# A change to a kernel

A Trainium2 kernel in raw Bass. Each change is traced through the code before it is run; then its result is given, and at the end why.

## The inputs

From the reference program:

~~~python
kernel_name = 'mk_decoder_preln_d1_seqx_r4_0e44dd'
~~~

The reference program's inputs, by name, type and shape:

~~~text
x: float32 [4, 512, 256]
ctx_768: float32 [4, 512, 192]
L0_attn_Wq: float32 [256, 256]
L0_attn_Wk: float32 [256, 256]
L0_attn_Wv: float32 [256, 256]
L0_attn_Wo: float32 [256, 256]
L0_attn_bo: float32 [256]
L0_xattn_Wq: float32 [256, 256]
L0_xattn_bq: float32 [256]
L0_xattn_Wkv: float32 [192, 512]
L0_xattn_bkv: float32 [512]
L0_xattn_Wo: float32 [256, 256]
L0_xattn_bo: float32 [256]
L0_ffn_gate_weight: float32 [8, 256]
L0_ffn_ln_gamma: float32 [256]
L0_ffn_ln_beta: float32 [256]
L0_ffn_wi: float32 [8, 256, 1024]
L0_ffn_wo: float32 [8, 1024, 256]
L0_ffn_conf_w1: float32 [128, 256]
L0_ffn_conf_b1: float32 [128]
L0_ffn_conf_w2: float32 [1, 128]
L0_ffn_conf_b2: float32 [1]
L0_ffn_comp_w: float32 [1, 256]
L0_ffn_comp_b: float32 [1]
~~~

## The kernel

This version passes the check below. Parts that the changes do not touch are left out, as marked.

~~~python
from contextlib import ExitStack
import concourse.bass as bass
from concourse import mybir
P = 128
F32 = mybir.dt.float32
F32R = mybir.dt.float32r
BF16 = mybir.dt.bfloat16
I32 = mybir.dt.int32
ALU = mybir.AluOpType
ACT = mybir.ActivationFunctionType
AX_X = mybir.AxisListType.X
B, S, D = 4, 512, 256
DC = 192
H, HD = 16, 16
E, I, CAP = 8, 1024, 512
N_TOK = B * S
T = S // P
C = D // P
CK = DC // 2
G, GH = 4, 4
# ... lines 21 to 32 left out
C_ALL = C_SIN + T * HD
SEGMENTS = [(0, 0), (0, 1), (0, 2), (1, 0), (0, 3), (1, 1), (1, 2), (1, 3)]
# ... lines 35 to 37 left out
JOBS = [(a, b, g) for a, b in SEGMENTS for g in range(G)]
SLOTS_OF_JOB = T * GH
AT_MAX, AT_MAX_MOVE, AT_MAX_SEND = 19, 20, 21
AT_EXP, AT_PV = 27, 31
AT_OT = AT_PV + SLOTS_OF_JOB + 2
AT_NORM = AT_OT
N_SLOTS = SLOTS_OF_JOB * (len(JOBS) - 1) + AT_NORM + 2
N_S, N_E = 3, 2
PARTS_OF = {"lnx": 6, "lny": 6, "fin": 7, "xT": 2, "qk": 4, "v": 2, "rT": 5, "kc": 3, "vc": 2, "oT": 2, "o": 2, "yT": 2,
            "qc": 3, "tT": 2, "logit": 1, "rank": 1}
AHEAD = [(f, n) for f in (("lnx", 0), ("xT", 0), ("qk", 0), ("rT", 0), ("v", 0)) for n in range(PARTS_OF[f[0]])]
FILL = {}
def add_fills():
    def put(step, slot, f, every=1):
        for n in range(PARTS_OF[f[0]]):
            FILL.setdefault(min(step * SLOTS_OF_JOB + slot + n * every, N_SLOTS - 1), []).append((f, n))
    for s in range(len(SEGMENTS) + 1):
        at = G * s
        if s + 1 < len(SEGMENTS):
            a, b = SEGMENTS[s + 1]
            if a == 0:
                put(at, 4, ("lnx", b))
                put(at, 11, ("xT", b), 2)
# ... lines 61 to 63 left out
            else:
                put(at, 2, ("lny", b))
                put(at, 10, ("yT", b), 2)
# ... lines 67 to 69 left out
        if s > 0:
# ... lines 71 to 73 left out
            if a == 1:
                put(at + 2, 14, ("fin", b))
                put(at + 3, 8, ("tT", b), 2)
# ... lines 77 to 80 left out
NO_BANK = ("lnx", "lny", "fin")
S_USES = ([(h, tiles) for h in range(GH) for tiles in ((3,), (0, 2), (1,))],
          [(h, (q,)) for h in range(GH) for q in range(T)])
def at_slot(slot, stage):
    j, n = divmod(slot - stage, SLOTS_OF_JOB)
    return (JOBS[j], n) if 0 <= j < len(JOBS) else (None, n)
# ... lines 87 to 89 left out
def scores_at(slot):
    j, n = at_slot(slot, 0)
    return [(j, k) for k in range(n * len(S_USES[j[0]]) // SLOTS_OF_JOB, (n + 1) * len(S_USES[j[0]]) // SLOTS_OF_JOB)] if j else []
# ... lines 93 to 95 left out
def walk():
    for f, n in AHEAD:
        yield ("fill", f, n)
    for slot in range(N_SLOTS):
        yield ("slot", slot)
        for f, n in FILL.get(slot, ()):
            yield ("fill", f, n)
class Counts:
    def __init__(self):
        self.ring, self.score, self.exp, self.split, self.norm, self.bias = {}, {}, {}, {}, {}, {}
        self.norms = []
        for w in walk():
            if w[0] == "fill":
                _, f, n = w
                if f[0] in NO_BANK:
                    if n == 0:
                        self.norm[f] = len(self.norm)
                        self.norms.append(f)
                        if f[0] != "fin":
                            self.bias[f] = len(self.bias)
                elif f[0] not in SPLIT_KINDS:
                    self.ring[f + (n,)] = len(self.ring)
                elif n < PARTS_OF[f[0]] - 1:
                    self.ring[f + (n,)] = len(self.ring)
                    self.split[f + (n,)] = len(self.split)
            else:
                slot = w[1]
                for use in scores_at(slot):
                    self.score[use] = len(self.score)
                j, n = at_slot(slot, AT_EXP)
                if j:
                    self.exp[j, n] = len(self.exp)
                if job_at(slot, AT_MAX):
# ... lines 129 to 135 stand in the diff
    ydram = nc.dram_tensor("ydram", [SLOTS, D], F32, kind="Internal")
    resid = nc.dram_tensor("resid", [B, S, D], F32, kind="Internal")
    with ExitStack() as stack:
        def sb(name, shape, dt=F32):
            return stack.enter_context(nc.sbuf_tensor(name, shape, dt))
        def sem(name):
            return stack.enter_context(nc.semaphore(name))
        def two(name):
            return [sem(name + "0"), sem(name + "1")]
        cst = sb("cst", [P, C_ALL])
        cosT = cst[:, C_COS:C_COS + T * HD].rearrange("p (t d) -> p t d", t=T)
        sinT = cst[:, C_SIN:C_SIN + T * HD].rearrange("p (t d) -> p t d", t=T)
        identf = cst[:, 0:P]
        cstb = sb("cstb", [P, 4 * P], BF16)
        prefb, maskqb, maskkb, identb = (cstb[:, n * P:(n + 1) * P] for n in range(4))
        onesb = sb("onesb", [P, P], BF16)
        with ExitStack() as early:
            def sbw(name, shape, dt=F32):
                return early.enter_context(nc.sbuf_tensor(name, shape, dt))
            wqkv_sb = sbw("wqkv_sb", [P, C, 3 * D])
            awo_sb = sbw("wo_sb", [P, C, D])
            xwq_sb = sbw("xwq_sb", [P, C, D])
            xwkv_sb = sbw("xwkv_sb", [CK, 2, 2 * D])
            ctx_sb = sbw("ctx_sb", [CK, 2, S])
            rs = sbw("rs", [P, 2, 2 * D])
            parts = sbw("parts", [P, NPB, 3, S], BF16)
        w_raw = sb("w_raw", [P, 2, 2 * C * I])
# ... lines 163 to 168 stand in the diff
        gate_sb = sb("gate_sb", [P, C, E])
        xn = [sb("xn0", [P, T, D]), sb("xn1", [P, T, D])]
        tok = sb("tok", [P, T, D])
        xnT = sb("xnT", [P, C, S])
        att = sb("att", [P, T, D])
        attT = sb("attT", [P, C, S])
        pv_sb = sb("pv_sb", [P, S])
        rem32 = sb("rem32", [P, 2, S])
        rsum = sb("rsum", [P, 2, T, GH])
        mx = sb("mx", [P, 2, GH, T])
        nmx = sb("nmx", [P, 2, 2, GH * T], BF16)
# ... lines 180 to 197 left out
        gidx = sb("gidx", [P, B, T], I32)
        wtok = sb("wtok", [P, B, T])
        with ExitStack() as attention:
# ... lines 201 to 206 left out
            xb = [sba(f"xb{n}", [P, T, D]) for n in range(B)]
# ... lines 208 to 226 left out
        yg, rg = (k[:, :, :].rearrange("p h s -> p (h s)").bitcast(F32).rearrange("p (n d) -> p n d", n=B * T) for k in kst)
# ... lines 228 to 231 left out
        ps = stack.enter_context(nc.psum_tensor("ps", [P, 8, S], F32))
        s_bank = [ps[:, n, :] for n in range(N_S)]
# ... lines 234 to 236 left out
        d_cst, d_w, d_ctx, d_out, d_zero = (sem(n) for n in ("d_cst", "d_w", "d_ctx", "d_out", "d_zero"))
        d_wqkv = sem("d_wqkv")
        d_x = [sem(f"d_x{n}") for n in range(B)]
# ... lines 240 to 251 left out
        s_full, s_free = sem("s_full"), sem("s_free")
# ... lines 253 to 256 left out
        res_ready, d_res = sem("res_ready"), [sem(f"d_res{b}") for b in range(B)]
        tokg_ready, tok_ready = sem("tokg_ready"), sem("tok_ready")
        ez_ready, oh_ready = sem("ez_ready"), sem("oh_ready")
        idx_ready, d_scat = sem("idx_ready"), sem("d_scat")
# ... lines 261 to 282 left out
        def part(f, n, level):
            k_side = f[0] == "kc" or f[0] == "rT" and n % 2 == 1
            return parts[:, cnt.split[f + (n,)] % NPB, PLACE_OF["k" if k_side else "q"][level], :]
        def full(eng, name):
            n = cnt.ring[name]
            eng.wait_ge(ring_full[n % 2], n // 2 + 1)
        def bank(name):
            return r_bank[cnt.ring[name] % 2]
        def filled(ins, name):
            ins.then_inc(ring_full[cnt.ring[name] % 2], 1)
        def moved(eng, *names):
            for n in (0, 1):
                wait(eng, ring_moved[n], max([cnt.ring[name] // 2 + 1 for name in names if cnt.ring[name] % 2 == n], default=0))
        def ring_uses(n):
            return (len(cnt.ring) + 1 - n) // 2
        def moves(ins, name):
            ins.then_inc(ring_moved[cnt.ring[name] % 2], 1)
# ... lines 300 to 305 left out
        def _(sp):
# ... lines 307 to 312 left out
            def load_wi(e, par):
                sp.dma_start(w_raw[:, par, 0:C * I], wi[e]).then_inc(d_wi[par], 16)
            def load_wo(e, par):
                sp.dma_start(w_raw[:, par, C * I:2 * C * I], wo_e[e]).then_inc(d_wo[par], 16)
# ... lines 317 to 327 left out
            def stack_first(k):
                sp.wait_ge(d_spill[k], 16)
                stack_heads(k, spilled[k][1][0], d_first, 0, GH)
            def spill_part(f, n):
                k = cnt.split[f + (n,)]
                sp.wait_ge(lo_ready, k + 1)
                if k == NPB:
                    sp.wait_ge(d_first, 2 * 16 * (1 + len(Q_PLACES)))
                if k >= NPB:
                    sp.wait_ge(*sent[k - NPB])
                sp.dma_start(spill[k % NPB], parts[:, k % NPB, :, :]).then_inc(d_spill[k % NPB], 16)
# ... lines 339 to 344 stand in the diff
                kind, b = f[0:2]
                if kind in SPLIT_KINDS and n > 0:
                    spill_part(f, n - 1)
                if f == ("vc", B - 1) and n == 1:
                    full(sp, ("vc", B - 1, 1))
                    sp.wait_ge(rot_ready, B * T)
                    for par in range(2):
                        load_wi(par, par)
                        load_wo(par, par)
# ... lines 354 to 362 stand in the diff
            load_rows(0)
            sp.dma_start(cst[:, :], consts).then_inc(d_cst, 16)
            sp.dma_start(wqkv_sb[:, :, :], wqkv.rearrange("(c p) n -> p c n", p=P)).then_inc(d_wqkv, 16)
            sp.dma_start(cstb[:, :], constb.bitcast(BF16)).then_inc(d_cst, 16)
            sp.dma_start(junk[:, :], consts[:, C_JUNK:C_JUNK + T]).then_inc(d_cst, 16)
            load_rows(1)
            for k in kst:
                sp.dma_start(k[SROWS:XROWS, :, :].rearrange("p h s -> p (h s)"), ones.bitcast(BF16)).then_inc(d_ones, 16)
            for dst, src in ((wo_sb[0], wo), (xwq_sb, xwq), (wo_sb[1], xwo), (gate_sb, gateT)):
                sp.dma_start(dst[:, :, :], src.rearrange("(c p) n -> p c n", p=P)).then_inc(d_w, 16)
# ... lines 373 to 378 stand in the diff
                load_rows(b)
            for f, n in AHEAD:
                fill(f, n)
                if f[0] == "rT" and n in (1, 2):
                    stack_first(n - 1)
                if f[0] == "rT" and n == 2:
                    for k in range(2):
                        stk, done = spilled[0][1][0:2]
                        stack_heads(k, stk, done, GH, 2 * GH)
                        sent[k] = (done, stack_full(0, 0))
                        spilled.pop(0)
                if f[0] == "rT" and n > 2:
                    stack_next()
            for slot in range(N_SLOTS):
                j = job_at(slot, AT_MAX_SEND + 3)
                if j and (spilled or JOBS.index(j) < E):
                    sp.wait_ge(d_max[PAR[j[0], j[1]]][j[2]], max_rows_sent(j))
                    while spilled:
                        stack_next()
                if j and JOBS.index(j) < E:
                    clear_slots(JOBS.index(j))
                for f, n in FILL.get(slot, ()):
                    fill(f, n)
            def load_slots(e, par):
                sp.dma_start(dsp[:, par, :, :], disp[bass.ds(e * CAP, CAP), :].rearrange("(t p) d -> p t d", p=P)).then_inc(d_dsp[par], 16)
            for n in (0, 1):
                sp.wait_ge(ring_full[n], ring_uses(n))
# ... lines 406 to 411 stand in the diff
                for par in range(2):
                    sp.wait_ge(wi_lo_ready, u * 4 + par * 2 + 2)
                    load_wi((u * 2 + (par + 2)) % E, par)
                    sp.wait_ge(wo_lo_ready, u * 4 + par * 2 + 2)
                    load_wo((u * 2 + (par + 2)) % E, par)
                    sp.wait_ge(t_full, u * (2 * C) + (par + 2) * C)
                    load_slots((u * 2 + (par + 3)) % E, 1 - par)
                    wait_credit(sp, y_free, u * 4 + 2 * par + 2)
                    sp.dma_start(ydram[bass.ds(u * (2 * CAP) + par * CAP, CAP), :].rearrange("(t p) d -> p t d", p=P),
                                 yb[:, par, :, :]).then_inc(d_y[par], 16)
# ... lines 422 to 427 stand in the diff
                sp.dma_start(out[b].rearrange("(t p) d -> p t d", p=P), rg[:, 4 * b:4 * b + 4, :]).then_inc(d_out, 16)
            sp.wait_ge(d_out, 16 * B)
            for par in range(2):
                sp.wait_ge(d_wi[par], 8 * E + 16)
                sp.wait_ge(d_wo[par], 8 * E + 16)
                sp.wait_ge(d_dsp[par], 8 * E + (32, 16)[par])
        @block.gpsimd
        def _(pool):
            pool.memset(onesb[:, :], 1.0).then_inc(c_ready, 1)
            pool.memset(count[:, :], 0.0).then_inc(c_ready, 1)
            pool.memset(tok[:, :, :], 0.0).then_inc(z_ready, 1)
            for p in range(2):
                pool.memset(v_rows(p, 0, T)[:, :, :, HD:VS], 1.0).then_inc(v_ready, 1)
                pool.memset(V[p][:, :, H * VS:VW], 1.0).then_inc(v_ready, 1)
# ... lines 442 to 451 stand in the diff
                    add_bias(0, b)
                if f == ("v", 0) and n == 1:
                    add_bias(0, 0)
                if kind == "lny" and n == 5:
                    add_bias(1, b)
                if kind == "qk":
                    moved(pool, f + (n,))
                    pool.tensor_tensor(rot[:, n, :], rot[:, n, :], rs[:, n % 2, :], ALU.add).then_inc(rot_ready, 1)
                if kind in SPLIT_KINDS and n > 0:
                    k = cnt.split[f + (n - 1,)]
                    pool.wait_ge(mid_ready, k + 1)
                    pool.tensor_tensor(part(f, n - 1, 2), rem32[:, k % 2, :], part(f, n - 1, 1), ALU.subtract).then_inc(lo_ready, 1)
                if f == ("fin", B - 1) and n == 0:
# ... lines 465 to 482 stand in the diff
            for par in range(2):
                wait_credit(pool, d_y[par], 8 * E)
            for n in range(16):
                pool.indirect_dma_start(yg[:, n, :], None, ydram[:, :],
                                        bass.IndirectOffsetOnAxis(ap=gidx[:, n // T, n % T:n % T + 1], axis=0)).then_inc(d_yg[n], 16)
        @block.scalar
        def _(act):
            def move(name, dst, func=ACT.Copy, src=None, **kw):
                full(act, name)
                moves(act.activation(dst, bank(name) if src is None else src, func, **kw), name)
            def exp(j, m):
                kt, h = divmod(m, GH)
                q0 = kt * P if j[0] == 0 else 0
                n = cnt.exp[j, m]
                act.wait_ge(e_full, n + 1)
                act.activation(prob[:, kt, h, q0:S], e_bank[n % N_E][:, q0:S], ACT.Exp, scale=SCALE).then_inc(e_done, 1)
# ... lines 499 to 505 stand in the diff
                    full(act, f + (n,))
                    if bias is None:
                        ins = act.activation(part(f, n, 0), bank(f + (n,)), ACT.Copy)
                    else:
                        ins = act.activation(part(f, n, 0), bank(f + (n,)), ACT.Identity, bias=bias[:, n:n + 1])
                    ins.then_inc(hi_ready, 1)
                if n > 0:
                    k = cnt.split[f + (n - 1,)]
                    moved(act, f + (n - 1,))
                    act.activation(part(f, n - 1, 1), rem32[:, k % 2, :], ACT.Copy).then_inc(mid_ready, 1)
            def weights_high(par, n):
                q = slice(n * I, (n + 1) * I)
                act.activation(w_hi[:, par, q], w_raw[:, par, q], ACT.Copy).then_inc(w_hi_ready, 1)
            def max_job(j):
                a, b, g = j
                k = JOBS.index(j)
                moved(act, ("max", j))
                for part in range(2):
                    act.dma_start(qst[PAR[a, b]][SROWS + part:SROWS + part + 1, GH * g:GH * g + GH, :].rearrange("p h (t c) -> p (h t) c", c=P),
                                 mrow[16 * part:16 * part + 16, k % 2, :]).then_inc(d_max[PAR[a, b]][g], 16)
            def fill(f, n):
                kind, b = f[0:2]
                if f == ("fin", B - 1) and n == 0:
                    act.wait_ge(pv_full, len(JOBS))
                    act.wait_ge(d_wi[0], 16)
# ... lines 531 to 538 stand in the diff
                    name = f + (n,)
                    move(name, v_rows(PAR[0, b], 2 * n, 2 * n + 2)[:, :, :, 0:HD], src=bank(name).rearrange("p (t h d) -> p t h d", t=2, h=H))
                if kind in SPLIT_KINDS:
                    split(f, n)
                if kind == "logit":
                    moved(act, f + (0,))
                    act.activation(ez[:, :, :], z[:, :, :], ACT.Exp).then_inc(ez_ready, 1)
            for w in walk():
                if w[0] == "fill":
                    fill(*w[1:])
                else:
                    slot = w[1]
                    if job_at(slot, AT_PV + SLOTS_OF_JOB):
                        j = job_at(slot, AT_PV + SLOTS_OF_JOB)
                        act.wait_ge(pv_full, JOBS.index(j) + 1)
                        if JOBS.index(j) > 0:
                            full(act, ("ot", JOBS[JOBS.index(j) - 1]))
                        act.activation(pv_sb[:, :], pv_bank, ACT.Copy).then_inc(pv_moved, 1)
                    j, n = at_slot(slot, AT_EXP)
                    if j:
                        exp(j, n)
                    if job_at(slot, AT_MAX_SEND):
                        max_job(job_at(slot, AT_MAX_SEND))
            def slots_high(par):
# ... lines 563 to 568 stand in the diff
                for par in range(2):
                    def hidden(width):
                        for n in range(IC):
                            act.wait_ge(h_full, u * (2 * IC) + par * IC + n + 1)
                            act.activation(h_hi[:, n, 0:width], ps[:, 2 + n % 4, 0:width], ACT.Gelu).then_inc(h_hi_ready, 1)
                            act.activation(h_all[:, n, 0:width], ps[:, 2 + n % 4, 0:width], ACT.Gelu).then_inc(h_free, 1)
                            if n in (1, 2):
                                act.wait_ge(d_wi[1 - par], (u + par) * 16 + 16)
                                weights_high(1 - par, n - 1)
                            if n in (3, 4):
                                act.wait_ge(d_wo[1 - par], (u + par) * 16 + 16)
                                weights_high(1 - par, n - 1)
# ... lines 581 to 585 left out
        def _(pe):
            def take(name, *reads):
                for n in (0, 1):
                    counts = [cnt.ring[r] // 2 + 1 for r in reads if cnt.ring[r] % 2 == n]
                    counts += [cnt.ring[name] // 2] * (cnt.ring[name] % 2 == n)
                    wait(pe, ring_moved[n], max(counts, default=0))
                return bank(name)
            def turn(name, src, ready=None, value=None, reads=()):
                dst = take(name, *reads)
                for t in range(T):
                    if ready is not None:
                        pe.wait_ge(ready, value + t + 1)
                    mm = pe.transpose(dst[:, t * P:(t + 1) * P], src(t), identf)
                filled(mm, name)
# ... lines 600 to 603 left out
            def score(j, n):
# ... lines 605 to 608 left out
                k = cnt.score[j, n]
                wait(pe, s_free, k - N_S + 1)
                dst, o = s_bank[k % N_S], 0
                for qt in tiles:
# ... lines 613 to 615 left out
                    if a == 0:
                        mm = pe.matmul(dst[:, o + w - P:o + w], identb, maskqb, start=False, stop=True, skip_group_check=True)
                    o += w
                mm.then_inc(s_full, 1)
            def score_T(j, m):
# ... lines 621 to 623 left out
                n = cnt.exp[j, m]
# ... lines 625 to 632 left out
                if a == 0:
                    mm = pe.matmul(dst[:, q0:q0 + P], identb, maskkb, start=False, stop=True, skip_group_check=True)
                mm.then_inc(e_full, 1)
            def values(j, m):
                a, b, g = j
                kt, hh = divmod(m, GH)
                if m == 0:
                    wait(pe, pv_moved, JOBS.index(j))
                    if g == 0:
                        moved(pe, *(((("v", b, n) if a == 0 else ("vc", b, n)) for n in range(2))))
                if hh == 0:
                    pe.wait_ge(e_done, cnt.exp[j, m + GH - 1] + 1)
                q0 = kt * P if a == 0 else 0
                mm = pe.matmul(pv_bank[32 * hh:32 * hh + 32, q0:S], V[PAR[a, b]][:, kt, VS * (GH * g + hh):VS * (GH * g + hh) + 2 * HD], prob[:, kt, hh, q0:S],
                               start=(kt == 0), stop=True, skip_group_check=True)
                if m == SLOTS_OF_JOB - 1:
                    mm.then_inc(pv_full, 1)
            def turn_max(j):
                name = ("max", j)
                k = JOBS.index(j)
# ... lines 653 to 659 stand in the diff
                        pe.wait_ge(d_first, 2 * 16 * (1 + len(Q_PLACES)))
                    if n == 0 and (g % 2 == 0 and j != JOBS[0] or j == JOBS[1]):
                        for d in (d_q, d_k):
                            pe.wait_ge(d[PAR[a, b]][g // 2], stack_full(a, b))
                    score(j, n)
                for j, m in values_at(slot):
                    values(j, m)
                j, m = at_slot(slot, AT_EXP)
                if j:
                    score_T(j, m)
                if job_at(slot, AT_MAX):
                    turn_max(job_at(slot, AT_MAX))
                if job_at(slot, AT_OT):
                    j = job_at(slot, AT_OT)
                    pe.wait_ge(pv_moved, JOBS.index(j) + 1)
# ... lines 675 to 685 stand in the diff
                    pe.wait_ge(d_wqkv, 16)
                    dst = take(f + (n,), ("xT", b, 0), ("xT", b, 1))
                    filled(product(dst, C, lambda c: xnT[:, c, n * P:(n + 1) * P], lambda c: wqkv_sb[:, c, 0:2 * D]), f + (n,))
                if kind == "rT" and n < 4:
                    j = (0, 2, 1, 3)[n]
# ... lines 691 to 697 stand in the diff
                    dst = take(f + (n,), ("yT", b, 0), ("yT", b, 1))
                    filled(product(dst, C, lambda c: xwq_sb[:, c, n * P:(n + 1) * P], lambda c: xnT[:, c, :]), f + (n,))
                if kind in ("v", "vc", "o"):
                    chunks, lhs, rhs, reads = {
                        "v": (C, xnT, wqkv_sb[:, :, 2 * D:3 * D], ()),
                        "vc": (2, ctx_sb, xwkv_sb[:, :, D:2 * D], ()),
                        "o": (C, attT, wo_sb[f[-1] % 2], (("oT",) + f[1:] + (0,), ("oT",) + f[1:] + (1,))),
                    }[kind]
                    dst = take(f + (n,), *reads)
                    for i in range(2):
                        t = 2 * n + i
                        mm = product(dst[:, i * D:(i + 1) * D], chunks, lambda c: lhs[:, c, t * P:(t + 1) * P], lambda c: rhs[:, c, :])
                    filled(mm, f + (n,))
                if kind == "logit":
                    dst = take(f + (0,), ("tT", b, 0), ("tT", b, 1))
                    for t in range(T):
                        mm = product(dst[:, t * E:(t + 1) * E], C, lambda c: xnT[:, c, t * P:(t + 1) * P], lambda c: gate_sb[:, c, :])
# ... lines 715 to 729 left out
            pe.wait_ge(c_ready, 2)
            for w in walk():
                if w[0] == "fill":
                    fill(*w[1:])
                else:
                    slot_work(w[1])
            def turn_slots(par, loads, used):
                pe.wait_ge(d_dsp[par], loads)
                for c in range(C):
                    if used is not None:
                        pe.wait_ge(t_free, used + c)
# ... lines 741 to 747 stand in the diff
                pe.wait_ge(ring_moved[n], ring_uses(n))
            def product3(dst, chunks, lhsT_hi, lhsT_lo, rhs_hi, rhs_lo):
                k = 0
                for c in range(chunks):
                    for lhsT, rhs in ((lhsT_hi, rhs_hi), (lhsT_hi, rhs_lo), (lhsT_lo, rhs_hi)):
                        k += 1
                        mm = pe.matmul(dst, lhsT(c), rhs(c), start=(k == 1), stop=(k == 3 * chunks))
                return mm
            pe.wait_ge(count_ready, 1)
            with pe.Fori(0, E // 2) as u:
                for par in range(2):
# ... lines 759 to 790 left out
        def _(dve):
# ... lines 792 to 796 left out
            def rsqrt_start(twice):
                k = slice(0, 2 if twice else 1)
                v, guess, dst = var2[:, k, :], guess2[:, k, :], rstd2[:, k, :]
                link(dve.tensor_scalar(var2[:, 0, :], mv[:, :, 1], EPS, None, ALU.add))
                if twice:
                    link(dve.scalar_tensor_tensor(out=var2[:, 1, :], in0=var2[:, 0, :], scalar=EPS, in1=mv[:, :, 1],
                                                  op0=ALU.mult, op1=ALU.add))
                link(dve.tensor_scalar(guess.bitcast(I32), v.bitcast(I32), 1, None, ALU.logical_shift_right))
                link(dve.tensor_scalar(dst.bitcast(I32), guess.bitcast(I32), -1.0, float(0x5f3759df), ALU.mult, ALU.add))
                newton_step(twice)
            def newton_step(twice):
# ... lines 808 to 811 left out
                link(dve.scalar_tensor_tensor(out=dst, in0=guess, scalar=1.5, in1=dst, op0=ALU.add, op1=ALU.mult))
            def norm_part(f, n):
                b, k = f[1], cnt.norm[f]
                if n == 4 and k >= 2:
                    kind, before = cnt.norms[k - 2]
                    if kind == "fin":
                        dve.wait_ge(d_res[before], 16)
                    else:
                        for c in range(C):
                            full(dve, ("xT" if kind == "lnx" else "yT", before, c))
                if n in (0, 1):
                    for t in (2 * n, 2 * n + 1):
                        i = dve.bn_stats(stats[:, t, :], xb[b][:, t, :])
                    link(i)
                if n == 2:
# ... lines 827 to 829 left out
                    rsqrt_start(f[0] == "fin")
                if n == 3:
                    newton_step(f[0] == "fin")
                    newton_step(f[0] == "fin")
                if n in (4, 5):
                    for t in (2 * n - 8, 2 * n - 7):
                        dve.tensor_scalar(xn[k % 2][:, t, :], xb[b][:, t, :], mv[:, t, 0:1], rstd2[:, 0, t:t + 1],
                                          ALU.subtract, ALU.mult).then_inc(xn_ready, 1)
            def rope(f, t):
                name = f + (t,)
                full(dve, name)
# ... lines 841 to 853 left out
            def split(f, n):
                k = cnt.split[f + (n,)]
                bias = {"kc": bk_sb, "qc": bq_sb}.get(f[0])
                dve.wait_ge(hi_ready, k + 1)
                wait(dve, lo_ready, k - 1)
                if bias is None:
                    ins = dve.tensor_tensor(rem32[:, k % 2, :], bank(f + (n,)), part(f, n, 0), ALU.subtract)
                else:
                    ins = dve.scalar_tensor_tensor(out=rem32[:, k % 2, :], in0=bank(f + (n,)), scalar=bias[:, n:n + 1],
                                                   in1=part(f, n, 0), op0=ALU.add, op1=ALU.subtract)
                moves(ins, f + (n,))
            def maxima(j, n):
                a, b, g = j
                hh, tiles = S_USES[a][n]
                k = cnt.score[j, n]
                dve.wait_ge(s_full, k + 1)
                o = 0
                for qt in tiles:
                    w = (qt + 1) * P if a == 0 else S
                    i = dve.tensor_reduce(mx[:, JOBS.index(j) % 2, hh, qt:qt + 1], s_bank[k % N_S][:, o:o + w], AX_X, ALU.max)
                    o += w
                i.then_inc(s_free, 1)
            def negate(j):
                par = JOBS.index(j) % 2
                dve.wait_ge(s_free, cnt.score[j, len(S_USES[j[0]]) - 1] + 1)
# ... lines 879 to 882 left out
            def max_rows(j):
                k = JOBS.index(j)
                full(dve, ("max", j))
                if k >= 2:
                    a, b, g = JOBS[k - 2]
                    dve.wait_ge(d_max[PAR[a, b]][g], max_rows_sent(JOBS[k - 2]))
                moves(dve.tensor_copy(mrow[:, k % 2, :], bank(("max", j)).bitcast(BF16)[0:2 * GH * T, 0:P]), ("max", j))
            def normalise(j):
                a, b, g = j
                k = JOBS.index(j) % 2
                full(dve, ("ot", j))
# ... lines 894 to 898 left out
            def route_logits(f):
                full(dve, f + (0,))
# ... lines 901 to 909 left out
                link(dve.tensor_reduce(col(DEN), ez[:, :, :], AX_X, ALU.add))
# ... lines 911 to 917 left out
            def route_ranks(f):
                b = f[1]
                full(dve, f + (0,))
                pr = bank(f + (0,))
                link(dve.tensor_tensor(rk[:, :, :], pr[:, 0:T * E].rearrange("p (t e) -> p t e", t=T),
                                          count[:, :].rearrange("p (o e) -> p o e", o=1).to_broadcast([P, T, E]), ALU.add))
                moves(dve.tensor_tensor(count[:, :], pr[:, T * E:(T + 1) * E], count[:, :], ALU.add), f + (0,))
                link(dve.tensor_tensor(rk[:, :, :], rk[:, :, :], onehot[:, :, :], ALU.mult))
                link(dve.tensor_reduce(col(RANK), rk[:, :, :], AX_X, ALU.add))
                dve.tensor_scalar(col(KEEP), col(RANK), float(CAP), None, ALU.is_lt)
                link(dve.tensor_scalar(col(BASE), col(LAST), -float(CAP), float(SLOTS), ALU.mult, ALU.add))
                link(dve.tensor_tensor(col(KRANK), col(KEEP), col(RANK), ALU.mult))
                dve.tensor_tensor(wtok[:, b, :], col(PROB), col(KEEP), ALU.mult)
                link(dve.tensor_tensor(col(KRANK), col(BASE), col(KRANK), ALU.add))
# ... lines 932 to 934 left out
                dve.tensor_tensor(sidx[:, :], col(PICK), junk[:, :], ALU.add).then_inc(idx_ready, 1)
                link(dve.tensor_scalar(junk[:, :], junk[:, :], float(S), None, ALU.add))
                if b == B - 1:
                    dve.tensor_copy(icount[:, :], count[:, :]).then_inc(count_ready, 1)
                moved(dve, f + (0,))
            def fill(f, n):
                kind, b = f[0:2]
                if kind == "lnx" and n == 0:
                    dve.wait_ge(d_x[b], 16)
                if kind in ("lnx", "lny"):
                    norm_part(f, n)
                if kind == "qk":
# ... lines 947 to 953 stand in the diff
                    full(dve, f + (n,))
                    src = bank(f + (n,)).rearrange("p (t h d) -> p t h d", t=2, h=H)
                    for i in range(2):
                        ins = dve.tensor_tensor(v_rows(PAR[1, b], 2 * n + i, 2 * n + i + 1)[:, 0, :, 0:HD], src[:, i, :, :],
                                                bv_sb.rearrange("p (h d) -> p h d", h=H), ALU.add)
                    moves(ins, f + (n,))
                if kind == "o":
                    dve.wait_ge(bias_ready, cnt.bias[("lnx", "lny")[f[2]], b] + 1)
                    full(dve, f + (n,))
                    rows = xb[b][:, 2 * n:2 * n + 2, :]
                    moves(dve.tensor_tensor(rows, bank(f + (n,)).rearrange("p (t d) -> p t d", t=2), rows, ALU.add), f + (n,))
                    moved(dve, f + (n,))
                if kind == "fin" and n < 6:
                    norm_part(f, n)
                    if n == 3:
# ... lines 969 to 975 stand in the diff
                    wait(dve, d_scat, b * (16 * T))
                    for t in range(T):
                        dve.scalar_tensor_tensor(out=tok[:, t, :], in0=xn[cnt.norm[f] % 2][:, t, :], scalar=scale2[:, t:t + 1], in1=gam_sb,
                                                 op0=ALU.mult, op1=ALU.mult).then_inc(tokg_ready, 1)
                if kind == "logit":
                    if b == B - 1:
                        dve.wait_ge(tok_ready, B * T)
                        for k in (2, 3):
                            dve.wait_ge(w_hi_ready, k + 1)
                            weights_low(dve, 0, k, wo_lo_ready)
                    route_logits(f)
# ... lines 987 to 993 left out
            for slot in range(N_SLOTS):
                for j, n in scores_at(slot):
                    maxima(j, n)
                    if n == len(S_USES[j[0]]) - 1:
                        negate(j)
                if job_at(slot, AT_MAX_MOVE):
                    max_rows(job_at(slot, AT_MAX_MOVE))
                if job_at(slot, AT_NORM):
                    normalise(job_at(slot, AT_NORM))
                for f, n in FILL.get(slot - 1, ()):
                    if f[0] not in NO_BANK:
                        fill(f, n)
                for f, n in FILL.get(slot, ()):
                    if f[0] in NO_BANK or slot == N_SLOTS - 1:
# ... lines 1008 to 1013 stand in the diff
                slots_low(0, c)
            with dve.Fori(0, E // 2) as u:
                for par in range(2):
                    def hidden_parts(width):
                        w = slice(0, width)
                        for n in range(IC):
                            wait_credit(dve, h_free, u * (2 * IC) + par * IC + n + 1)
                            dve.wait_ge(h_hi_ready, u * (2 * IC) + par * IC + n + 1)
                            dve.tensor_tensor(h_lo[:, n, w], h_all[:, n, w], h_hi[:, n, w].bitcast(F32), ALU.subtract).then_inc(h_split, 1)
                            if n in (2, 3, 4, 5):
                                dve.wait_ge(w_hi_ready, u * 8 + par * 4 + 3 + n)
# ... lines 1025 to 1036 left out
            dve.wait_ge(d_rg, 16 * B)
            for n in range(16):
                dve.wait_ge(d_yg[n], 16)
                dve.scalar_tensor_tensor(out=rg[:, n, :], in0=yg[:, n, :], scalar=wtok[:, n // T, n % T:n % T + 1], in1=rg[:, n, :],
                                         op0=ALU.mult, op1=ALU.add).then_inc(o_ready, 1)
    return nc
def kernel(**inputs):
# ... lines 1044 to 1048 left out
    def get(name):
        return np.asarray(inputs[name])
    consts = np.zeros((P, C_ALL), f)
    i = np.arange(P)
    consts[:, C_ID:C_ID + P] = i[:, None] == i[None, :]
    constb = np.concatenate([i[:, None] < i[None, :], np.where(i[None, :] > i[:, None], f(-1e30), f(0)),
# ... lines 1055 to 1057 left out
    consts[:, C_REV:C_REV + E] = E - np.arange(E)
    consts[:, C_JUNK:C_JUNK + T] = SLOTS + np.arange(T)[None, :] * P + i[:, None]
    freqs = f(1.0) / f(10000.0) ** (np.arange(HD // 2, dtype=f) / f(HD // 2))
    angle = (np.arange(S, dtype=f)[:, None] * freqs[None, :]).reshape(T, P, HD // 2).transpose(1, 0, 2)
    consts[:, C_COS:C_COS + T * HD] = np.repeat(np.cos(angle), 2, axis=2).reshape(P, T * HD)
    consts[:, C_SIN:C_SIN + T * HD] = np.stack([-np.sin(angle), np.sin(angle)], axis=3).reshape(P, T * HD)
    bkv = get("L0_xattn_bkv")
    arrays = {
        "x": get("x"),
        "ctxT": get("ctx_768").transpose(0, 2, 1),
        "consts": consts,
        "constb": bf16(constb),
        "ones": bf16(np.ones((2, H * S), f)),
        "wqkv": np.concatenate([get("L0_attn_Wq"), get("L0_attn_Wk"), get("L0_attn_Wv")], axis=1),
        "wo": get("L0_attn_Wo"),
        "xwq": get("L0_xattn_Wq"),
        "xwkv": get("L0_xattn_Wkv"),
        "xwo": get("L0_xattn_Wo"),
        "bq": get("L0_xattn_bq").reshape(C, P).T,
        "bk": bkv[0:D].reshape(C, P).T,
# ... lines 1078 to 1083 stand in the diff
    arrays = {k: np.ascontiguousarray(a) for k, a in arrays.items()}
    nc = bacc.Bacc("TRN2", target_bir_lowering=False, num_devices=1)
    args = [nc.dram_tensor("in_" + k, a.shape, mb.dt.from_np(a.dtype), kind="ExternalInput").ap() for k, a in arrays.items()]
    args.append(nc.dram_tensor("out_0", (B, S, D), F32, kind="ExternalOutput").ap())
    build(nc, *args)
    r = run_bass_kernel_spmd(nc, [{"in_" + k: a for k, a in arrays.items()}], core_ids=[0])
    return r.results[0]["out_0"]
~~~

## The check

Each version is built for the chip and then run in the instruction-level simulator with its race detector on. The run must end, and the outputs must be finite and agree with the reference within bounds. A version can fail by a data race, a semaphore race, a deadlock, NaN or inf, wrong values, a read of memory that it has not written, or a refusal by the build. The simulator fills memory that was never written with NaN and refuses most reads of bytes that still belong to an earlier tile.

## Change 1, to the kernel above

~~~diff
--- before.py
+++ after.py
@@ -129,7 +129,7 @@
                     self.ring[("max", job_at(slot, AT_MAX))] = len(self.ring)
                 if job_at(slot, AT_OT):
                     self.ring[("ot", job_at(slot, AT_OT))] = len(self.ring)
-def build(nc, x, ctxT, consts, constb, ones, wqkv, wo, xwq, xwkv, xwo, bq, bk, rows5, gateT, wi, wo_e, out):
+def build(nc, x, ctxT, consts, constb, ones, wqkv, wo, xwq, xwkv, xwo, bq, bk, rows5, gateT, betT, wi, wo_e, out):
     cnt = Counts()
     spill = nc.dram_tensor("spill", [NPB, P, 3, S], BF16, kind="Internal")
     disp = nc.dram_tensor("disp", [SLOTS + N_TOK, D], F32, kind="Internal")
@@ -163,6 +163,7 @@
         wo_sb = [awo_sb, sb("xwo_sb", [P, C, D])]
         bq_sb = sb("bq_sb", [P, C])
         bk_sb = sb("bk_sb", [P, C])
+        betT_sb = sb("betT_sb", [P, C])
         rows_sb = sb("rows_sb", [P, 5, D])
         bo_sb = [rows_sb[:, 0, :], rows_sb[:, 1, :]]
         bv_sb, gam_sb, bet_sb = (rows_sb[:, n, :] for n in (2, 3, 4))
@@ -339,6 +340,9 @@
                 spilled.append((k, stack_places(f)[n], f))
             def load_rows(b):
                 sp.dma_start(xb[b][:, :, :], x[b].rearrange("(t p) d -> p t d", p=P)).then_inc(d_x[b], 16)
+            def store_residual(b):
+                sp.wait_ge(res_ready, b + 1)
+                sp.dma_start(resid[b].rearrange("(t p) d -> p t d", p=P), xn[cnt.norm["fin", b] % 2][:, :, :]).then_inc(d_res[b], 16)
             def load_ctx(b):
                 sp.dma_start(ctx_sb[:, :, :], ctxT[b].rearrange("(c p) n -> p c n", p=CK)).then_inc(d_ctx, 16)
             def fill(f, n):
@@ -354,9 +358,8 @@
                 if kind == "vc" and n == 1 and b + 1 < B:
                     full(sp, ("vc", b, 1))
                     load_ctx(b + 1)
-                if kind == "fin" and n == PARTS_OF["fin"] - 1:
-                    sp.wait_ge(res_ready, b + 1)
-                    sp.dma_start(resid[b].rearrange("(t p) d -> p t d", p=P), xn[cnt.norm[f] % 2][:, :, :]).then_inc(d_res[b], 16)
+                if kind == "fin" and n == PARTS_OF["fin"] - 1 and b < B - 1:
+                    store_residual(b)
             def clear_slots(e):
                 sp.wait_ge(z_ready, 1)
                 sp.dma_start(disp[e * CAP:(e + 1) * CAP, :].rearrange("(t p) d -> p t d", p=P), tok[:, :, :]).then_inc(d_zero, 16)
@@ -373,6 +376,7 @@
             sp.dma_start(xwkv_sb[:, :, :], xwkv.rearrange("(c p) n -> p c n", p=CK)).then_inc(d_w, 16)
             sp.dma_start(bq_sb[:, :], bq).then_inc(d_w, 16)
             sp.dma_start(bk_sb[:, :], bk).then_inc(d_w, 16)
+            sp.dma_start(betT_sb[:, :], betT).then_inc(d_w, 16)
             sp.dma_start(rows_sb[:, :, :], rows5).then_inc(d_w, 16)
             load_ctx(0)
             for b in range(2, B):
@@ -406,6 +410,7 @@
             sp.wait_ge(d_scat, B * T * 16)
             for par in range(2):
                 load_slots(par, par)
+            store_residual(B - 1)
             sp.wait_ge(t_full, C)
             load_slots(2, 0)
             with sp.Fori(0, E // 2) as u:
@@ -422,6 +427,7 @@
             for par in range(2):
                 wait_credit(sp, d_y[par], 8 * E)
             for b in range(B):
+                sp.wait_ge(d_res[b], 16)
                 sp.dma_start(rg[:, 4 * b:4 * b + 4, :], resid[b].rearrange("(t p) d -> p t d", p=P)).then_inc(d_rg, 16)
             for b in range(B):
                 sp.wait_ge(o_ready, 4 * b + 4)
@@ -442,10 +448,14 @@
             def add_bias(a, b):
                 f = ("lnx", "lny")[a], b
                 pool.wait_ge(xn_ready, (cnt.norm[f] + 1) * T)
-                pool.wait_ge(d_w, 16 * 8)
+                pool.wait_ge(d_w, 16 * 9)
                 for t in range(T):
                     ins = pool.tensor_tensor(xb[b][:, t, :], xb[b][:, t, :], bo_sb[a], ALU.add)
                 ins.then_inc(bias_ready, 1)
+            def residual(b):
+                pool.wait_ge(tokg_ready, b * T + T)
+                k = cnt.norm["fin", b] % 2
+                pool.tensor_tensor(xn[k][:, :, :], xn[k][:, :, :], xb[b][:, :, :], ALU.add).then_inc(res_ready, 1)
             def fill(f, n):
                 kind, b = f[0:2]
                 if kind == "lnx" and n == 5 and b > 0:
@@ -465,18 +475,22 @@
                     for k in (0, 1):
                         pool.wait_ge(w_hi_ready, k + 1)
                         weights_low(pool, 0, k, wi_lo_ready)
-                if kind == "fin" and n == 6:
+                if kind == "fin" and n == 6 and b < B - 1:
+                    residual(b)
+                if kind == "tT" and n == 1:
+                    for c in range(C):
+                        full(pool, ("tT", b, c))
                     for t in range(T):
-                        pool.wait_ge(tokg_ready, b * T + t + 1)
                         pool.tensor_tensor(tok[:, t, :], tok[:, t, :], bet_sb, ALU.add).then_inc(tok_ready, 1)
-                    k = cnt.norm[f] % 2
-                    pool.tensor_tensor(xn[k][:, :, :], xn[k][:, :, :], xb[b][:, :, :], ALU.add).then_inc(res_ready, 1)
                 if kind == "rank":
+                    pool.wait_ge(tok_ready, b * T + T)
                     pool.wait_ge(idx_ready, b + 1)
                     pool.wait_ge(d_zero, 16 * E)
                     for t in range(T):
                         pool.indirect_dma_start(disp[:, :], bass.IndirectOffsetOnAxis(ap=sidx[:, t:t + 1], axis=0),
                                                 tok[:, t, :], None).then_inc(d_scat, 16)
+                    if b == B - 1:
+                        residual(b)
             for w in walk():
                 if w[0] == "fill":
                     fill(*w[1:])
@@ -499,7 +513,7 @@
             def split(f, n):
                 bias = {"kc": bk_sb, "qc": bq_sb}.get(f[0])
                 if bias is not None:
-                    act.wait_ge(d_w, 16 * 8)
+                    act.wait_ge(d_w, 16 * 9)
                 if n < PARTS_OF[f[0]] - 1:
                     k = cnt.split[f + (n,)]
                     wait(act, d_spill[k % NPB], 16 * (k // NPB))
@@ -531,8 +545,11 @@
                     act.wait_ge(d_wo[0], 16)
                     for k in range(4):
                         weights_high(0, k)
-                if kind in ("xT", "yT", "tT"):
+                if kind in ("xT", "yT"):
                     move(f + (n,), xnT[:, n, :])
+                if kind == "tT":
+                    act.wait_ge(d_w, 16 * 9)
+                    move(f + (n,), xnT[:, n, :], ACT.Identity, bias=betT_sb[:, n:n + 1])
                 if kind == "oT":
                     move(f + (n,), attT[:, n, :])
                 if kind == "v":
@@ -563,6 +580,7 @@
                 for c in range(C):
                     act.activation(x_hi[:, par, c, :], ps[:, c, :], ACT.Copy).then_inc(x_hi_ready, 1)
             act.wait_ge(t_full, C)
+            act.wait_ge(res_ready, B)
             slots_high(0)
             act.wait_ge(count_ready, 1)
             with act.Fori(0, E // 2) as u:
@@ -653,7 +671,14 @@
                 dst = take(name).bitcast(BF16)
                 pe.wait_ge(mx_ready, k + 1)
                 filled(pe.transpose(dst[0:2 * GH * T, 0:P], nmx[:, k % 2, :, :].rearrange("p j n -> p (j n)"), identb), name)
+            def keep_warm(n):
+                for _ in range(n):
+                    pe.matmul(s_bank[2][:, :], identb, cstb[:, :], start=True, stop=True)
             def slot_work(slot):
+                if slot == SLOTS_OF_JOB * len(JOBS):
+                    pe.wait_ge(s_free, len(cnt.score))
+                if slot >= SLOTS_OF_JOB * len(JOBS):
+                    keep_warm(1)
                 for j, n in scores_at(slot):
                     a, b, g = j
                     if j == JOBS[0] and n == 0:
@@ -675,11 +700,13 @@
                     turn(("ot", j), lambda t: pv_sb[:, t * P:(t + 1) * P])
             def fill(f, n):
                 kind, b = f[0:2]
+                if f == ("fin", B - 1) and n == 0:
+                    keep_warm(24)
                 if kind in ("xT", "yT"):
                     k = cnt.norm["lnx" if kind == "xT" else "lny", b]
                     turn(f + (n,), lambda t: xn[k % 2][:, t, n * P:(n + 1) * P], xn_ready, T * k)
                 if kind == "tT":
-                    turn(f + (n,), lambda t: tok[:, t, n * P:(n + 1) * P], tok_ready, b * T)
+                    turn(f + (n,), lambda t: tok[:, t, n * P:(n + 1) * P], tokg_ready, b * T)
                 if kind == "oT":
                     turn(f + (n,), lambda t: att[:, t, n * P:(n + 1) * P], reads=(("ot", (f[2], b, G - 1)),))
                 if kind == "qk":
@@ -691,7 +718,7 @@
                     turn(f + (n,), lambda t: rot[:, t, j * P:(j + 1) * P], rot_ready, b * T)
                 if kind == "kc" and n < C:
                     pe.wait_ge(d_ctx, 16 * b + 16)
-                    pe.wait_ge(d_w, 16 * 8)
+                    pe.wait_ge(d_w, 16 * 9)
                     dst = take(f + (n,))
                     filled(product(dst, 2, lambda c: xwkv_sb[:, c, n * P:(n + 1) * P], lambda c: ctx_sb[:, c, :]), f + (n,))
                 if kind == "qc" and n < C:
@@ -741,7 +768,8 @@
                     for t in range(T):
                         mm = pe.transpose(ps[:, c, :][:, t * P:(t + 1) * P], dsp[:, par, t, c * P:(c + 1) * P], identf)
                     mm.then_inc(t_full, 1)
-            pe.wait_ge(s_free, len(cnt.score))
+            pe.wait_ge(idx_ready, B)
+            keep_warm(28)
             turn_slots(0, 16, None)
             pe.wait_ge(e_done, len(cnt.exp))
             for n in (0, 1):
@@ -947,7 +975,7 @@
                     dve.wait_ge(d_cst, 48)
                     rope(f, n)
                 if kind == "kc":
-                    dve.wait_ge(d_w, 16 * 8)
+                    dve.wait_ge(d_w, 16 * 9)
                 if kind in SPLIT_KINDS and n < PARTS_OF[kind] - 1:
                     split(f, n)
                 if kind == "vc":
@@ -969,7 +997,7 @@
                         link(dve.tensor_tensor(scale2[:, :], var2[:, 0, :], rstd2[:, 0, :], ALU.mult))
                         link(dve.tensor_tensor(scale2[:, :], scale2[:, :], rstd2[:, 1, :], ALU.mult))
                 if kind == "fin" and n == 6:
-                    dve.wait_ge(d_w, 16 * 8)
+                    dve.wait_ge(d_w, 16 * 9)
                     if b == 0:
                         dve.wait_ge(d_zero, 16 * E)
                     dve.wait_ge(xn_ready, (cnt.norm[f] + 1) * T)
@@ -1008,6 +1036,7 @@
                         fill(f, n)
             def slots_low(par, c):
                 dve.tensor_tensor(x_lo[:, par, c, :], ps[:, c, :], x_hi[:, par, c, :].bitcast(F32), ALU.subtract).then_inc(t_free, 1)
+            dve.wait_ge(res_ready, B)
             dve.wait_ge(count_ready, 1)
             for c in range(C):
                 dve.wait_ge(x_hi_ready, c + 1)
@@ -1078,6 +1107,7 @@
         "rows5": np.broadcast_to(np.stack([get("L0_attn_bo"), get("L0_xattn_bo"), bkv[D:2 * D], get("L0_ffn_ln_gamma"),
                                            get("L0_ffn_ln_beta")])[None], (P, 5, D)),
         "gateT": get("L0_ffn_gate_weight").T,
+        "betT": get("L0_ffn_ln_beta").reshape(C, P).T,
         "wi": get("L0_ffn_wi").reshape(E, C, P, I).transpose(0, 2, 1, 3).reshape(E, P, C * I),
         "wo_e": get("L0_ffn_wo").reshape(E, IC, P, D).transpose(0, 2, 1, 3).reshape(E, P, IC * D),
     }
~~~

### Trace

1. Hunks in order.
- `build` takes `betT`; `betT_sb` [128,2] F32 is new.
- SP: `store_residual(b)` is factored out. It runs at `fin` n=6 for b<3 and, for b=3, after the first two `load_slots`. One more DMA goes on `d_w`.
- The final `rg` loads wait on `d_res[b]`.
- Pool: `d_w` waits become 144. `residual(b)` touches `xn`, `xb` and `res_ready`. The beta add on `tok` moves to `tT` n=1. `rank` waits `tok_ready`. `residual(3)` follows the last scatters.
- ACT: `tT` moves use Identity with a bias; `res_ready` is waited before `slots_high(0)`.
- PE: `keep_warm` writes `s_bank[2]`. There is a wait at slot 512, `tT` now waits `tokg_ready`, and `idx_ready` replaces the late `s_free` wait.
- DVE: `d_w` waits become 144; `res_ready` is waited before `slots_low`.
- Host: the `betT` array.

2. `d_w` count. The loop over `wo, xwq, xwo, gateT` gives 4, then `xwkv`, `bq`, `bk`, `betT` and `rows5` give 9, so 144. Five visible waits move from 16*8 to 16*9, and a sixth is added in ACT's `tT`. As all DMAs share the semaphore, only the full sum is safe, and 144 is the full sum. Whether left-out lines hold another wait cannot be seen.

3. Argument order. The host dict puts `betT` after `gateT` and before `wi`, and `build` takes it in the same place. `beta.reshape(C,P).T` gives element [p,c] = beta[c*128+p], shape [128,2], matching `betT_sb`. The space added is 8 bytes a partition before padding.

4. Does the bias reach the right axis? `turn` for part n transposes `tok[:, t, n*P:(n+1)*P]`, so output partitions are features n*128+p. `bias=betT_sb[:, n:n+1]` is a per-partition pointer. `move` forwards `**kw`, and `split` already uses the same form with Identity. Scale 1 plus a bias is one fp32 add, the same addition Pool made earlier. Logits are therefore unchanged.

5. `tok` for b=0. DVE writes scaled rows, with `tokg_ready` reaching 4. PE waits `tokg_ready` at b*T+t+1 = 1..4 and transposes. Pool's in-place add could overwrite what PE reads; it first executes `full(pool, ("tT", b, c))` for both c, and each count is raised by the last transpose of its turn. TensorE matmuls complete in program order, so all eight reads are over. For b=3, `tokg_ready` ends at 16 and the same lines hold.

6. Scatter. `rank` now has `pool.wait_ge(tok_ready, b * T + T)`, which orders the Pool writes before the DMAs that read `tok`. The next DVE write of `tok` waits `d_scat` at b*64, the full sum of previous scatters. No reader of the old rows remains, since both PE turns precede the beta add.

7. `xn`. `residual(b)` waits `tokg_ready` b*4+4, so DVE has read all four tiles of `xn` before the in-place add. `store_residual` waits `res_ready` b+1. Reuse by a later norm waits `d_res[before]` at n=4; this remains. After `fin` of b=3 no norm follows in the printed lines.

8. Does the later Pool position create a cycle? Pool at `tT` n=1 waits on PE's same walk item. PE there needs `tokg_ready` from DVE's `fin` n=6 and older ring moves. DVE's `fin` n=6 needs `d_scat` of the previous batch, issued at an earlier `rank`. DVE's `logit` for b=3 waits `tok_ready` 16; the Pool work behind it needs only PE's `tT`. Every edge points backward in the walk.

9. `keep_warm` operands. The stationary operand is `identb` [128,128] BF16, the moving one `cstb` [128,512] BF16, and the output 512 fp32 columns, one 2 KiB bank. `cstb` is wholly loaded and was used by earlier masks. Values include -1e30, finite, and 0 times it is 0.

10. Bank 2 against DVE. Jobs number 8*4=32, so scores end at slot 511. At slot 512 PE waits `s_free` at `len(cnt.score)`; each `maxima` use increments it once after its last reduce, so no DVE read of bank 2 remains. Is `fin` of b=3 perhaps earlier? It is put at step 34 slot 14, 558. With AT_OT=49, N_SLOTS = 16*31+49+2 = 547, so it is clamped to 546, after the wait. The 24 matmuls there are safe.

11. Can the slot 512 wait hang? DVE's maxima of slot 511 need PE scores already issued and the DVE work of slots up to 510. No line there needs PE beyond 511, so the wait is met.

12. Later banks. `turn_slots(0, ...)` writes banks 0 and 1, and the earlier `s_free` wait covers them. `keep_warm(28)` writes bank 2 again, with no reader. The expert loop uses bank 2 on the same engine, after it in order, and its first matmul has `start=True`. A `first_mm` clears bits only in its own bank, so the ring and `pv_bank` sums are untouched.

13. `pe.wait_ge(idx_ready, B)`: DVE raises it in `route_ranks`, whose rank matmuls PE has issued inside `walk()`. DVE's only later need from PE comes after. No cycle.

14. Late `residual(3)` reads `xb[3]`, whose `attention` storage ends before the expert buffers. Can an expert buffer overwrite it? ACT waits `res_ready` B before writing `x_hi`, and DVE waits it before `x_lo`; later hidden buffers follow those engines' order. SP's `load_slots(par, par)` writes `dsp` after `d_scat` 256, which does not order the residual add. The place of `dsp` is left out. A fault would need it to share bytes with `xb[3]` or `xn`, and no printed line shows that. The DVE weights write at `logit` was gated by `tok_ready` before, which also preceded the residual add, so its exposure is not new.

15. End waits. Pool issues scatters, then `residual(3)`, which needs `tokg_ready` 16, already met. ACT and DVE then pass `res_ready` 4. SP stores, waits `t_full`, and finally each `rg` load waits `d_res[b]` 16, closing the DRAM write-to-read on `resid`.

16. Weighing: no printed fault stands. The riskiest new access is Pool's add over `tok` against PE's transposes, closed by `full(pool, ("tT", b, c))`. The residual risk is the unseen placement of `dsp`, since the `xb[3]` read is now later. The forecast is a pass.

Verdict before the run: it passes the check (chance of passing: 82 in 100).

### Result

The version passed the check. It also gave the right result on a Trainium2 chip.

## Why change 1 passed

A near version failed with a semaphore race:

~~~text
SemaphoreRace: PE (I-7123) waits for semaphore $162 d_scat >= 208, which can be met by Pool (I-738) (incremented it to 208) and also by Pool (I-747) (incremented it to 256): on hardware the wait may pass after either.
~~~

From that version to this one:

~~~diff
--- before.py
+++ after.py
@@ -581,4 +581,5 @@
                     act.activation(x_hi[:, par, c, :], ps[:, c, :], ACT.Copy).then_inc(x_hi_ready, 1)
             act.wait_ge(t_full, C)
+            act.wait_ge(res_ready, B)
             slots_high(0)
             act.wait_ge(count_ready, 1)
@@ -768,6 +769,6 @@
                         mm = pe.transpose(ps[:, c, :][:, t * P:(t + 1) * P], dsp[:, par, t, c * P:(c + 1) * P], identf)
                     mm.then_inc(t_full, 1)
-            pe.wait_ge(d_scat, (B * T - 3) * 16)
-            keep_warm(16)
+            pe.wait_ge(idx_ready, B)
+            keep_warm(28)
             turn_slots(0, 16, None)
             pe.wait_ge(e_done, len(cnt.exp))
@@ -1036,4 +1037,5 @@
             def slots_low(par, c):
                 dve.tensor_tensor(x_lo[:, par, c, :], ps[:, c, :], x_hi[:, par, c, :].bitcast(F32), ALU.subtract).then_inc(t_free, 1)
+            dve.wait_ge(res_ready, B)
             dve.wait_ge(count_ready, 1)
             for c in range(C):
~~~

The easiest place to break is PE's wait before `keep_warm(28)`, just ahead of `turn_slots(0, 16, None)`. This version has `pe.wait_ge(idx_ready, B)`. `idx_ready` is raised by 1 once in each `route_ranks`, always by DVE, so the value 4 can come only from the fourth increment.

The near version had `pe.wait_ge(d_scat, (B * T - 3) * 16)`, which is (16 - 3) * 16 = 208. Each `rank` issues four scatters of 16. The last batch therefore starts at 192, and its four DMAs are in flight together on one semaphore. The message names Pool (I-738), counted to 208, and Pool (I-747), counted to 256, as two ways to meet the wait. The deciding rule is in the message. The Trainium skill's DMA page gives the chip side: DMAs sharing a semaphore can fill each other's counts, so an intermediate value does not show which one landed.

The other printed `d_scat` waits are full sums. DVE waits `b * (16 * T)`, and the next batch's scatters follow `tok_ready`, which depends on DVE passing that wait. SP waits 256, the total.

In the near version the printed lines make this wait only time the warm-up: bank 2 is guarded by the `s_free` wait at slot 512, and the transposes by `d_dsp`. Harm on a chip from this wait is unlikely; the near version on a chip is not run. The near version also lacks the two `res_ready` waits on ACT and DVE; the message does not concern them.

The trace in hindsight. Step 13 came nearest the deciding point: it found who raises `idx_ready` and ruled out a cycle, but did not ask whether another increment could meet the wait. Step 6 applied the full-sum test to DVE's `d_scat` waits.

Step 8 is false in "the Pool work behind it needs only PE's `tT`": Pool's queue first holds, at `fin` of the last batch, waits on `w_hi_ready` for 1 and 2, raised by ACT. These stand earlier in the walk, so its finding of no cycle survives.

Step 14 left the place of `dsp` open because its lines are left out; the pass with the race detector shows no conflict there in the simulator. Step 12's account of bank 2 in the expert loop leaned partly on left-out PE lines, and step 2 allowed for unseen `d_w` waits.

To carry over. When a wait is moved or added on a semaphore that several in-flight DMAs share, check that its value is a full sum no later DMA can help reach, or use a semaphore raised once per event by one engine.
